# A change to a kernel

A Trainium2 kernel in raw Bass. Each change is traced through the code before it is run; then its result is given, and at the end why.

## The inputs

From the reference program:

~~~python
kernel_name = 'mk_perceiver_d1_seqx_r8_4dff60'
~~~

The reference program's inputs, by name, type and shape:

~~~text
x: float32 [64, 64, 128]
ctx_1024: float32 [64, 128, 128]
L0_xattn_Wq: float32 [128, 128]
L0_xattn_bq: float32 [128]
L0_xattn_Wk: float32 [128, 128]
L0_xattn_bk: float32 [128]
L0_xattn_Wv: float32 [128, 128]
L0_xattn_bv: float32 [128]
L0_xattn_Wo: float32 [128, 128]
L0_xattn_bo: float32 [128]
L0_xattn_gamma: float32 [128]
L0_xattn_beta: float32 [128]
L0_attn_Wq: float32 [128, 128]
L0_attn_bq: float32 [128]
L0_attn_Wk: float32 [128, 128]
L0_attn_bk: float32 [128]
L0_attn_Wv: float32 [128, 128]
L0_attn_bv: float32 [128]
L0_attn_Wo: float32 [128, 128]
L0_attn_bo: float32 [128]
L0_ffn_shared_w1: float32 [512, 128]
L0_ffn_shared_w2: float32 [128, 512]
L0_ffn_experts_w1: float32 [8, 512, 128]
L0_ffn_experts_w2: float32 [8, 128, 512]
L0_ffn_gate_w: float32 [8, 128]
~~~

## The kernel

This version passes the check below. Parts that the changes do not touch are left out, as marked.

~~~python
import numpy as np
import concourse.bass as bass
from concourse import mybir
from contextlib import ExitStack
F32 = mybir.dt.float32
F16 = mybir.dt.float16
BF16 = mybir.dt.bfloat16
U32 = mybir.dt.uint32
I32 = mybir.dt.int32
ALU = mybir.AluOpType
ACT = mybir.ActivationFunctionType
AX = mybir.AxisListType
B, S, SK, D = 64, 64, 128, 128
HEADS = 16
HD = D // HEADS
P = 128
EPS = 1e-5
E, HID = 8, 512
# ... lines 19 to 25 stand in the diff
CB = 4
GROUPS = 4
JH = 4
UNITS = PAIRS * GROUPS
VW = 2 * HD + 1
NE = E + 1
CH = HID // P
# ... lines 33 to 40 stand in the diff
BU = CH // 2
T = B * S
REGION = T + BR
ROW = D + 2
BLOCKS = -(-((2 * T + E * (BR - 1)) // BR) // 8) * 8
LB = 8
N0 = BEFORE * CH
N1 = N0 + BLOCKS * BU
NU = N1 + (FG - BEFORE) * CH
NOWHERE = 1 << 20
ROWS = ["xbq", "xbk", "xbv", "xbo", "abq", "abk", "abv", "abo", "gamma", "beta"]
MATS = ["xWq", "xWk", "xWv", "xWo", "aWq", "aWk", "aWv", "aWo"]
# ... lines 53 to 61 left out
GATE_STEPS = 9
# ... lines 63 to 69 left out
WSCALE = 256.0
# ... lines 71 to 75 left out
def need(eng, sem, value):
    if not isinstance(value, int) or value > 0:
        eng.wait_ge(sem, value)
def perceiver(nc, x, ctx, mats, rows, sw1, sw2, ew1, ew2, gate_w, out):
    es = ExitStack()
    with es:
        def sb(name, shape, dt=F32):
            return es.enter_context(nc.sbuf_tensor(name, shape, dt))
        def sem(name):
            return es.enter_context(nc.semaphore(name))
        attention = ExitStack()
        def asb(name, shape, dt=F32):
            return attention.enter_context(nc.sbuf_tensor(name, shape, dt))
        x_all = sb("x_all", [P, NT, D])
        x2T_hi = sb("x2T_hi", [P, NT * P], F16)
        x2T_lo = sb("x2T_lo", [P, NT * P], F16)
# ... lines 92 to 98 stand in the diff
        minus_half = sb("minus_half", [P, 2])
# ... lines 100 to 106 stand in the diff
        gateT = vec[:, len(ROWS):len(ROWS) + E]
        gate_hi = sb("gate_hi", [P, E], F16)
        gate_lo = sb("gate_lo", [P, E], F16)
        iota8 = sb("iota8", [P, E])
        before = sb("before", [P, P], F16)
        ones16 = sb("ones16", [P, P], F16)
        region = sb("region", [P, E])
        block_no = sb("block_no", [1, BLOCKS + 1])
        block_no_i = sb("block_no_i", [1, BLOCKS + 1], I32)
        fills = sb("fills", [1, T // BR])
        fills_i = sb("fills_i", [1, T // BR], I32)
# ... lines 118 to 123 stand in the diff
        W2_hi = sb("W2_hi", [P, NE * HID], F16)
        W2_lo = sb("W2_lo", [P, NE * HID], F16)
        lg = sb("lg", [P, NT, E])
        top = sb("top", [P, NT, 8])
        idx = sb("idx", [P, NT, 8], U32)
        idxf = sb("idxf", [P, NT, 2])
        g12 = sb("g12", [P, NT, 2])
        gtmp = sb("gtmp", [P, NT])
        chosen = [sb(f"chosen{n}", [P, NT, E], F16) for n in range(2)]
        either = sb("either", [P, NT, E], F16)
        row_at = sb("row_at", [P, NT, E])
        row_pick = sb("row_pick", [P, NT, E])
        row_f = sb("row_f", [P, NT, 2])
        row_no = sb("row_no", [P, 2, NT], U32)
        per_tile = sb("per_tile", [P, 2, E], F16)
        load = sb("load", [1, E])
        fill = sb("fill", [1, E, T // BR])
# ... lines 141 to 156 left out
        mat_in = asb("mat_in", [P, len(MATS), D])
        WT = asb("WT", [P, len(MATS), D])
# ... lines 159 to 169 left out
        V_hi = [asb(f"V_hi{r}", [P, CB * HEADS // 2, VW], F16) for r in range(2)]
        V_lo = [asb(f"V_lo{r}", [P, CB * HEADS // 2, VW], F16) for r in range(2)]
# ... lines 172 to 198 left out
        h32 = [sb(f"h32_{r}", [P, U_N]) for r in range(RING)]
        h_hi = [sb(f"h_hi{r}", [P, U_N], F16) for r in range(RING)]
        h_lo = [sb(f"h_lo{r}", [P, U_N], F16) for r in range(RING)]
        xrow = [sb(f"xrow{r}", [P, BT, ROW]) for r in range(LB)]
# ... lines 203 to 209 stand in the diff
        T_ps = bank[0:2]
        M_ps = bank[2:4]
        PV_ps = bank[4:6]
        X_ps = bank[6:8]
        XB = {n: X_ps[b] for n, _, _, b in MISC}
        W_ps = bank[2:6]
        G_ps = X_ps[0]
# ... lines 217 to 223 stand in the diff
        setup_pe, setup_ev, setup_dve = sem("setup_pe"), sem("setup_ev"), sem("setup_dve")
        mm = {n: sem(f"mm_{n}") for n in SLOT_OF}
        ev = {n: sem(f"ev_{n}") for n in SLOT_OF}
        m_done, max_done = sem("m_done"), sem("max_done")
        t_done, exp_done = sem("t_done"), sem("exp_done")
        v_done, norm_done, norm_step = sem("v_done"), sem("norm_done"), sem("norm_step")
        p_hi_done, p_lo_dve, p_lo_pool = sem("p_hi_done"), sem("p_lo_dve"), sem("p_lo_pool")
        q_ready, k_hi_ready, v_hi_ready = sem("q_ready"), sem("k_hi_ready"), sem("v_hi_ready")
        qm_hi_ready, qlo_full, qm_lo_ready = sem("qm_hi_ready"), sem("qlo_full"), sem("qm_lo_ready")
        LN = ["x", "y", "x1", "x2"]
        stat = {n: sem(f"stat_{n}") for n in LN}
        vpe_done = {n: sem(f"vpe_{n}") for n in LN}
        rstd_done = {n: sem(f"rstd_{n}") for n in LN}
        normed = {n: sem(f"normed_{n}") for n in LN}
        xb_done, yg_done, x1_done, x1b_done = sem("xb_done"), sem("yg_done"), sem("x1_done"), sem("x1b_done")
        x2_done = ev["z"]
        sm_max, nbias_done, p2_done, rrs_done = sem("sm_max"), sem("nbias_done"), sem("p2_done"), sem("rrs_done")
        x2T_hi_done = sem("x2T_hi_done")
        wt_pe, wt_hi, wt_lo = sem("wt_pe"), sem("wt_hi"), sem("wt_lo")
        lg_ev, gate_step, gate_exp = sem("lg_ev"), sem("gate_step"), sem("gate_exp")
        u_done, silu_done, hhi_done, hlo_done = sem("u_done"), sem("silu_done"), sem("hhi_done"), sem("hlo_done")
        d_done, y_done = sem("d_done"), sem("y_done")
        picked, placed, padded = sem("picked"), sem("placed"), sem("padded")
        table, tables_ready = sem("table"), sem("tables_ready")
        row_step, rows_full, block_seen = sem("row_step"), sem("rows_full"), sem("block_seen")
        listed_done = sem("listed_done")
# ... lines 250 to 256 stand in the diff
        x_v = x.rearrange("(t two) s d -> (two s) t d", two=2)
        out_v = out.rearrange("(t two) s d -> (two s) t d", two=2)
        ctx_v = ctx.rearrange("b k d -> k b d")
        def two_tiles(h):
            return slice(2 * h, 2 * h + 2) if isinstance(h, int) else bass.ds(h * 2, 2)
        def one_tile(h, t):
# ... lines 263 to 270 stand in the diff
                step(i * 2 + 1, 1)
            for h in range(HALVES - 2, HALVES + 2):
                step(h, h % 2)
        def beside(h, s):
            return s if isinstance(h, int) and h == PART_STEP else None
        def weights_at(h, s):
            n = h * UNITS + s - WEIGHTS_FROM if isinstance(h, int) else -1
# ... lines 278 to 288 left out
        def low_part(eng, h, s):
            eng.wait_ge(p_hi_done, UNITS * h + s + 1)
            need(eng, v_done, UNITS * h + s - 3)
            eng.tensor_tensor(p_lo[:, s % 4, :], p32[:, s % 2, :], p_hi[:, s % 4, :],
                              ALU.subtract).then_inc(low_of(h, s)[0], 1)
        def bank_free(eng, name, h):
            at = [n for n, *_ in MISC].index(name)
            own = MISC[at][3]
            for back in list(range(at - 1, -1, -1)) + list(range(len(MISC) - 1, at, -1)):
                n, _, rel, b = MISC[back]
                hh = h + rel - (1 if back > at else 0)
                if b == own and runs(n, hh):
                    eng.wait_ge(ev[n], 1 if n in ONCE else (hh + 1) * (2 if n == "z" else 1))
                    return
        def one(n):
# ... lines 304 to 321 stand in the diff
                load(i * 2 + 1, 1)
            for n in range(2 * NE):
                e = n // 2
                w = ((ew1, ew2)[n % 2][e] if e < E else (sw1, sw2)[n % 2])
                need(sp, wt_pe, n - 3)
                sp.dma_start(w_in[:, n % 4, :, :],
                             w.rearrange("(c p) d -> p c d", p=P) if n % 2 == 0 else w.rearrange("d (c h) -> d c h", h=P)
                             ).then_inc(w_loaded[n % 4], 16)
            sp.wait_ge(consts_pool, CONSTS)
            sp.dma_start(listed[E * REGION:E * REGION + BR, :].rearrange("(a p) d -> p a d", p=P),
                         padding[:, :, :]).then_inc(padded, 16)
            sp.wait_ge(tables_ready, 3)
            for e in range(E):
                first = sp.value_load(pad0[0:1, e:e + 1], min_val=0, max_val=E * REGION - BR)
                sp.dma_start(listed[bass.ds(first, BR), :].rearrange("(a p) d -> p a d", p=P),
                             padding[:, :, :]).then_inc(padded, 16)
            sp.wait_ge(padded, 16 * (E + 1))
            sp.wait_ge(listed_done, 16 * 2 * NT)
            def fetch(i):
                for b in range(LB):
                    need(sp, scattered[b % RING], i * (32 * LB // RING) + 32 * (b // RING - 1))
                    first = sp.value_load(row0[0:1, one(i * LB + b)], min_val=0, max_val=E * REGION)
                    sp.dma_start(xrow[b][:, :, :], listed[bass.ds(first, BR), :].rearrange("(a p) d -> p a d", p=P)
                                 ).then_inc(loaded[b], 16)
            fetch(0)
            with sp.Fori(1, BLOCKS // LB) as i:
                fetch(i)
            for r in range(RING):
# ... lines 350 to 359 stand in the diff
                if g >= BEFORE:
                    sp.wait_ge(y_done, BEFORE + BLOCKS + g - BEFORE + 1)
                sp.dma_start(out_v[:, tiles, :], x_all[:, tiles, :]).then_inc(stored, 16)
            sp.wait_ge(stored, 16 * FG)
        @block.gpsimd
        def _(pool):
            pool.dma_start(gate_in[:, :], gate_w).then_inc(gate_loaded, 16)
            pool.memset(ident[:, :], 0.0).then_inc(consts_pool, 1)
            pool.memset(head_sel[:, :, :], 1.0).then_inc(consts_pool, 1)
            pool.memset(causal[:, :], 0.0).then_inc(consts_pool, 1)
            pool.wait_ge(consts_pool, 3)
            pool.affine_select(out=ident[:, :], in_=ident[:, :], compare_op=ALU.not_equal, fill=1.0, base=0,
                               pattern=[[-1, P]], channel_multiplier=1).then_inc(consts_pool, 1)
            pool.affine_select(out=head_sel[:, :, :], in_=head_sel[:, :, :], compare_op=ALU.is_ge, fill=0.0, base=0,
                               pattern=[[-JH * HD, GROUPS], [-HD, JH]], channel_multiplier=1).then_inc(consts_pool, 1)
            pool.affine_select(out=causal[:, :], in_=causal[:, :], compare_op=ALU.is_ge, fill=MASKED, base=0,
                               pattern=[[-1, P]], channel_multiplier=1).then_inc(consts_pool, 1)
            pool.wait_ge(consts_pool, 6)
            pool.affine_select(out=head_sel[:, :, :], in_=head_sel[:, :, :], compare_op=ALU.is_ge, fill=0.0,
                               base=HD - 1, pattern=[[JH * HD, GROUPS], [HD, JH]],
                               channel_multiplier=-1).then_inc(consts_pool, 1)
            pool.wait_ge(consts_pool, 7)
# ... lines 382 to 412 stand in the diff
                need(pool, normed[n], h * 2)
                pool.tensor_tensor(vpe[:, i, :], mv[:, i, :, 1], eps2[:, :], ALU.add).then_inc(vpe_done[n], 1)
                pool.wait_ge(vpe_done[n], h + 1)
                pool.tensor_tensor(rstd[:, i, :], vpe[:, i, :], minus_half[:, :], ALU.pow).then_inc(rstd_done[n], 1)
            def send(part, m):
# ... lines 418 to 423 left out
                pool.indirect_dma_start(out=listed[:, :], out_offset=bass.IndirectOffsetOnAxis(ap=row_no[:, n, t:t + 1], axis=0),
                                        in_=rows_of[:, t, n, :], in_offset=None).then_inc(listed_done, 16)
            sent = [0]
            def step(h, r):
                for s in range(UNITS):
# ... lines 429 to 436 left out
                    if s == 3 and valid(h + 1):
# ... lines 438 to 440 left out
                        pool.tensor_tensor(q_lo[:, :], q32[:, :], q_hi[:, :], ALU.subtract).then_inc(qlo_full, 1)
                        pool.wait_ge(qlo_full, h + 2)
                        need(pool, t_done, UNITS * h)
                        pool.tensor_tensor(qm_lo[1 - r][:, :, :, :],
                                           q_lo[:, :].rearrange("p (b q) -> p b q", q=S).unsqueeze(2).broadcast_to([P, CB, JH, S]),
                                           head_mask[:, :].unsqueeze(1).unsqueeze(3).broadcast_to([P, CB, JH, S]),
                                           ALU.mult).then_inc(qm_lo_ready, 1)
                    if s == 4 and valid(h - 1):
                        root("y", h - 1)
                        pool.wait_ge(normed["y"], (h - 1) * 2 + 2)
                        pool.tensor_tensor(yg[:, :, :], yn[:, :, :],
                                           bcast[:, 2:3, :].broadcast_to([P, 2, D]), ALU.mult).then_inc(yg_done, 1)
# ... lines 453 to 456 left out
                        pool.tensor_tensor(x1[1 - r][:, :, :], yg[:, :, :], xb[:, :, :], ALU.add).then_inc(x1_done, 1)
                    if s == 5 and valid(h - 1):
                        root("x1", h - 1)
                        pool.wait_ge(x1_done, h)
                        pool.tensor_tensor(x1b[1 - r][:, :, :], x1[1 - r][:, :, :],
                                           bcast[:, 1:2, :].broadcast_to([P, 2, D]), ALU.add).then_inc(x1b_done, 1)
                    if s == 0 and valid(h - 3):
                        root("x2", h - 3)
                    if s == 7 and valid(h):
                        pool.wait_ge(x_in, (h + 1) * 16)
# ... lines 467 to 474 stand in the diff
            for m in range(2 * (PARTS[1][1] - PARTS[1][0])):
                send(1, m)
            def scatter(i):
                for b in range(LB):
                    pool.wait_ge(y_done, i * LB + BEFORE + b + 1)
                    need(pool, block_seen, i * LB + b)
                    pool.tensor_tensor(wait_mark[:, :], eps2[:, 0:1], eps2[:, 0:1], ALU.add).then_inc(block_seen, 1)
                    for t in range(BT):
                        pool.indirect_dma_start(out=results[:, :],
                                                out_offset=bass.IndirectOffsetOnAxis(ap=xrow[b][:, t, D:D + 1].bitcast(U32), axis=0),
                                                in_=y_sb[b % RING][:, t, :], in_offset=None,
                                                bounds_check=2 * T - 1, oob_is_err=False).then_inc(scattered[b % RING], 16)
            scatter(0)
# ... lines 488 to 510 stand in the diff
            def weights_hi(n):
                act.wait_ge(wt_pe, n + 1)
                dst = (W1_hi, W2_hi)[n % 2]
                act.activation(dst[:, n // 2 * HID:n // 2 * HID + HID], W_ps[n % 4][:, :], ACT.Copy, scale=WSCALE).then_inc(wt_hi, 1)
            def second_weight(part):
                tiles = slice(*PARTS[part])
                act.wait_ge(gate_step, GATE_STEPS * part + 1)
                act.activation(gtmp[:, tiles], g12[:, tiles, 0], ACT.Exp).then_inc(gate_exp, 1)
            def evacuate(name, h, dst, src, func=ACT.Copy, **kw):
                act.wait_ge(mm[name], h + 1)
                act.activation(dst, src, func, **kw).then_inc(ev[name], 1)
            def step(h, r):
                a, b, c, d = h + 1, h - 1, h - 2, h - 3
                for s in range(UNITS):
# ... lines 525 to 587 left out
                    if s == 6 and valid(d):
                        act.wait_ge(mm["x2T"], d + 1)
                        act.activation(x2T_hi[:, half_cols(d)], XB["x2T"][:, 0:2 * P], ACT.Copy).then_inc(x2T_hi_done, 1)
# ... lines 591 to 597 left out
            def unit(n, k):
                act.wait_ge(u_done, n + 1)
                need(act, hlo_done, n - RING + 1)
                act.activation(h32[k % RING][:, :], U_ps[k % RING][:, :], ACT.Silu, scale=1.0 / WSCALE).then_inc(silu_done, 1)
                act.wait_ge(silu_done, n + 1)
                need(act, d_done, n - RING + 1)
                act.activation(h_hi[k % RING][:, :], h32[k % RING][:, :], ACT.Copy).then_inc(hhi_done, 1)
            def block_in(j, b):
                act.wait_ge(xT_pe, j + 1)
                if not isinstance(j, int) or j > 1:
                    act.wait_ge(u_done, j * BU + (N0 - 2 * BU + BU))
                act.activation(xT_hi[b % 2][:, :], X_ps[b % 2][:, 0:BR], ACT.Copy).then_inc(xT_hi_done, 1)
            def routed(i, end):
                for b in range(LB):
                    for q in range(BU):
# ... lines 613 to 619 stand in the diff
            second_weight(1)
            for n in range(EARLY * CH, N0):
                if n == N0 - BU:
                    block_in(0, 0)
                unit(n, n)
            routed(0, False)
            with act.Fori(1, BLOCKS // LB - 1) as i:
                routed(i, False)
            routed(BLOCKS // LB - 1, True)
            for n in range(N1, NU):
# ... lines 630 to 647 stand in the diff
                dve.memset(scratch[:, 2 * i:2 * i + 1], 0.0)
                for t in range(2):
                    dve.bn_stats(st[:, i, t, :], src[:, t, :]).then_inc(stat[n], 1)
                dve.wait_ge(stat[n], h * 4 + 2)
# ... lines 652 to 654 left out
            def normalise(n, h, src, dst):
                i = LN.index(n)
                dve.wait_ge(rstd_done[n], h + 1)
                dve.wait_ge(stat[n], h * 4 + 4)
                for t in range(2):
                    dve.tensor_scalar(dst[:, t, :], src[:, t, :], mv[:, i, t, 0:1], rstd[:, i, t:t + 1],
                                      ALU.subtract, ALU.mult).then_inc(normed[n], 1)
            def weights_lo(n):
                dve.wait_ge(wt_hi, n + 1)
                part = slice(n // 2 * HID, n // 2 * HID + HID)
                dve.scalar_tensor_tensor((W1_lo, W2_lo)[n % 2][:, part], W_ps[n % 4][:, :], WSCALE, (W1_hi, W2_hi)[n % 2][:, part],
                                         ALU.mult, ALU.subtract).then_inc(wt_lo, 1)
            def route(part, stage):
# ... lines 668 to 670 left out
                base = GATE_STEPS * part
# ... lines 672 to 734 left out
            def step(h, r):
# ... lines 736 to 828 left out
            def unit(n, k):
                dve.wait_ge(hhi_done, n + 1)
                need(dve, d_done, n - RING + 1)
                dve.tensor_tensor(h_lo[k % RING][:, :], h32[k % RING][:, :], h_hi[k % RING][:, :],
                                  ALU.subtract).then_inc(hlo_done, 1)
            def block_in(j, b):
                dve.wait_ge(xT_hi_done, j + 1)
                dve.tensor_tensor(xT_lo[b % 2][:, :], X_ps[b % 2][:, 0:BR], xT_hi[b % 2][:, :],
                                  ALU.subtract).then_inc(xT_lo_done, 1)
            def block_out(i, b):
                dve.wait_ge(d_done, i * (LB * BU) + N0 + b * BU + BU)
                need(dve, scattered[b % RING], i * (32 * LB // RING) + 32 * (b // RING))
                for t in range(BT):
                    last = dve.tensor_scalar(y_sb[b % RING][:, t, :], Y_ps[b % 2][:, t * D:t * D + D],
                                             xrow[b][:, t, D + 1:D + 2], None, ALU.mult)
                last.then_inc(y_done, 1)
            def shared_out(g):
                dve.wait_ge(d_done, (g + 1) * CH if g < BEFORE else N1 + (g - BEFORE + 1) * CH)
                tiles = x_all[:, g * GT:g * GT + GT, :]
# ... lines 848 to 858 stand in the diff
                tiles = x_all[:, g * GT:g * GT + GT, :]
                dve.tensor_tensor(tiles, tiles, buf[:, 0, :, :], ALU.add).then_inc(routed_added, 1)
            def routed(i, first, end):
                for b in range(LB):
                    for q in range(BU):
# ... lines 864 to 870 stand in the diff
                                block_out(i if b else i - 1, (b - 1) % LB)
            def shared_before(first, end):
                for n in range(first, end):
# ... lines 874 to 882 stand in the diff
                route(1, stage)
            dve.wait_ge(table, 1)
            dve.tensor_tensor(fill[:, :, :], load[:, :].unsqueeze(2).broadcast_to([1, E, T // BR]),
                              fills[:, :].unsqueeze(1).broadcast_to([1, E, T // BR]), ALU.is_gt).then_inc(table, 1)
            dve.tensor_tensor(pad0[:, :], load[:, :], region[0:1, :], ALU.add).then_inc(tables_ready, 1)
            dve.wait_ge(table, 2)
            dve.tensor_reduce(nblocks[:, :], fill[:, :, :], AX.X, ALU.add).then_inc(table, 1)
            dve.wait_ge(table, 3)
            dve.tensor_tensor(t88[:, :, :], nblocks[:, :].unsqueeze(1).broadcast_to([1, E, E]), upto[:, :, :],
                              ALU.mult).then_inc(table, 1)
            dve.wait_ge(table, 4)
            dve.tensor_reduce(last_block[:, :], t88[:, :, :], AX.X, ALU.add).then_inc(table, 1)
            dve.wait_ge(table, 5)
            dve.tensor_tensor(passed[:, :, :], block_no[:, :].unsqueeze(2).broadcast_to([1, BLOCKS + 1, E]),
                              last_block[:, :].unsqueeze(1).broadcast_to([1, BLOCKS + 1, E]), ALU.is_ge).then_inc(table, 1)
            dve.wait_ge(table, 6)
            dve.tensor_reduce(b_exp[:, :], passed[:, :, :], AX.X, ALU.add).then_inc(table, 1)
            dve.tensor_tensor(t408[:, :, :], passed[:, :, :], nblocks[:, :].unsqueeze(1).broadcast_to([1, BLOCKS + 1, E]),
                              ALU.mult).then_inc(table, 1)
            dve.wait_ge(table, 8)
            dve.tensor_reduce(b_first[:, :], t408[:, :, :], AX.X, ALU.add).then_inc(table, 1)
            dve.tensor_scalar(w_col[:, :], b_exp[:, :], float(HID), None, ALU.mult).then_inc(tables_ready, 1)
            dve.wait_ge(table, 9)
            dve.tensor_tensor(b_row[:, :], block_no[:, :], b_first[:, :], ALU.subtract).then_inc(table, 1)
            dve.wait_ge(table, 10)
            dve.tensor_scalar(b_first[:, :], b_exp[:, :], float(REGION), None, ALU.mult).then_inc(table, 1)
            dve.wait_ge(table, 11)
            dve.scalar_tensor_tensor(b_row[:, :], b_row[:, :], float(BR), b_first[:, :], ALU.mult, ALU.add).then_inc(table, 1)
            dve.wait_ge(table, 12)
            dve.tensor_scalar(row0[:, :], b_row[:, :], float(E * REGION), None, ALU.min).then_inc(tables_ready, 1)
            shared_before(EARLY * CH, N0)
            routed(0, True, False)
# ... lines 915 to 927 stand in the diff
            shared_out(FG - 1)
# ... lines 929 to 956 stand in the diff
                x = XB[name]
                if name == "xnT":
                    pe.wait_ge(normed["x"], 2 * h + 2)
                    for t in range(2):
                        last = pe.transpose(x[:, t * P:t * P + P], xn[:, t, :], ident[:, :])
                if name == "ctxT":
                    pe.wait_ge(ctx_loaded, 16 * h + 16)
                    for b in range(CB):
                        last = pe.transpose(x[:, b * P:b * P + P], ctx_in[:, parity["a"], b, :], ident[:, :])
# ... lines 966 to 1049 left out
            def step(h, r):
# ... lines 1051 to 1138 left out
            def shared_up(n):
                g, c = (n // CH) if n < N0 else BEFORE + (n - N1) // CH, n % CH
                tokens = slice(g * GT * P, (g + 1) * GT * P)
                up(n, n, lambda _: slice(E * HID + c * P, E * HID + c * P + P), (x2T_hi[:, tokens], x2T_lo[:, tokens]), U_N)
# ... lines 1143 to 1147 left out
            def block_rows(j, b, i):
                need(pe, xT_lo_done, j - 1)
                pe.wait_ge(loaded[b % LB], (i + b // LB) * 16 + 16)
                for t in range(BT):
                    last = pe.transpose(X_ps[b % 2][:, t * P:t * P + P], xrow[b % LB][:, t, 0:D], ident[:, :])
                last.then_inc(xT_pe, 1)
            def weights_of(j):
                return pe.value_load(w_col[0:1, one(j)], min_val=0, max_val=E * HID)
            def routed_up(i, b, q, col):
                j = i * LB + b
                if q == 0:
                    pe.wait_ge(xT_hi_done, j + 1)
                    pe.wait_ge(xT_lo_done, j + 1)
                up(i * (LB * BU) + N0 + b * BU + q, b * BU + q, lambda c: bass.ds(col + (q * BU + c) * P, P),
                   (xT_hi[b % 2][:, :], xT_lo[b % 2][:, :]), BR)
            def routed_down(i, b, q, col):
                if q == 0:
                    pe.wait_ge(y_done, i * LB + BEFORE + b - 1)
# ... lines 1166 to 1204 stand in the diff
            for name in ("x2T", "x1T", "z"):
                pe.wait_ge(ev[name], HALVES)
# ... lines 1207 to 1219 stand in the diff
          "aWq": "L0_attn_Wq", "aWk": "L0_attn_Wk", "aWv": "L0_attn_Wv", "aWo": "L0_attn_Wo",
          "xbq": "L0_xattn_bq", "xbk": "L0_xattn_bk", "xbv": "L0_xattn_bv", "xbo": "L0_xattn_bo",
          "abq": "L0_attn_bq", "abk": "L0_attn_bk", "abv": "L0_attn_bv", "abo": "L0_attn_bo",
          "gamma": "L0_xattn_gamma", "beta": "L0_xattn_beta"}
# ... lines 1224 to 1238 left out
~~~

## The check

Each version is built for the chip and then run in the instruction-level simulator with its race detector on. The run must end, and the outputs must be finite and agree with the reference within bounds. A version can fail by a data race, a semaphore race, a deadlock, NaN or inf, wrong values, a read of memory that it has not written, or a refusal by the build. The simulator fills memory that was never written with NaN and refuses most reads of bytes that still belong to an earlier tile.

## Change 1, to the kernel above

~~~diff
--- before.py
+++ after.py
@@ -19,7 +19,7 @@
 XSCALE = float(HD) ** -0.5
 ASCALE = float(D) ** -0.5
 MASKED = -1e30
-CONSTS = 57
+CONSTS = 56
 NT = B * S // P
 HALVES = 16
 PAIRS = 2
@@ -33,8 +33,9 @@
 RING = 4
 GT = 4
 FG = NT // GT
+AHEAD = 3
 EARLY = 3
-BEFORE = 4
+BEFORE = 6
 BT = 2
 BR = BT * P
 U_N = GT * P
@@ -92,7 +93,6 @@
         rows_of = sb("rows_of", [P, NT, 2, ROW])
         ident = sb("ident", [P, P])
         neg_ident = sb("neg_ident", [P, P], BF16)
-        ones_row = sb("ones_row", [1, P])
         head_sel = sb("head_sel", [P, GROUPS, JH])
         head_mask = sb("head_mask", [P, JH])
         causal = sb("causal", [P, P])
@@ -100,7 +100,6 @@
         eps2 = sb("eps2", [P, 2])
         scratch = sb("scratch", [P, 8])
         row_in = sb("row_in", [len(ROWS), D])
-        row1 = sb("row1", [1, 4, D])
         vec = sb("vec", [P, len(ROWS) + E])
         bcast = sb("bcast", [P, 4, D])
         gate_in = sb("gate_in", [E, D])
@@ -118,6 +117,7 @@
         upto = sb("upto", [1, E, E])
         padding = sb("padding", [P, BT, ROW])
         wait_mark = sb("wait_mark", [P, 1])
+        table_mark = sb("table_mark", [P, 1])
         w_in = sb("w_in", [P, 4, CH, P])
         W1_hi = sb("W1_hi", [P, NE * HID], F16)
         W1_lo = sb("W1_lo", [P, NE * HID], F16)
@@ -203,7 +203,7 @@
         xT_hi = [sb(f"xT_hi{r}", [P, BR], F16) for r in range(2)]
         xT_lo = [sb(f"xT_lo{r}", [P, BR], F16) for r in range(2)]
         y_sb = [sb(f"y_sb{r}", [P, BT, D]) for r in range(RING)]
-        yt = [sb(f"yt{r}", [P, 2, GT, D]) for r in range(2)]
+        yt = [sb(f"yt{g}", [P, 2, GT, D]) for g in range(FG)]
         listed = nc.dram_tensor("listed", (E * REGION + BR, ROW), F32).ap()
         results = nc.dram_tensor("results", (2 * T, D), F32).ap()
         bank = [es.enter_context(nc.psum_tensor(f"bank{n}", [P, 512], F32)) for n in range(8)]
@@ -217,7 +217,8 @@
         U_ps = bank[0:4]
         Y_ps = bank[4:6]
         R_ps = X_ps[0]
-        mats_in, rows_in, x_in, ctx_loaded = sem("mats_in"), sem("rows_in"), sem("x_in"), sem("ctx_loaded")
+        x_mats_in, a_mats_in = sem("x_mats_in"), sem("a_mats_in")
+        rows_in, x_in, ctx_loaded = sem("rows_in"), sem("x_in"), sem("ctx_loaded")
         w_loaded = [sem(f"w_loaded{r}") for r in range(4)]
         gate_loaded, gate_split = sem("gate_loaded"), sem("gate_split")
         consts, consts_pool = sem("consts"), sem("consts_pool")
@@ -250,7 +251,7 @@
         loaded = [sem(f"loaded{r}") for r in range(LB)]
         xT_pe, xT_hi_done, xT_lo_done = sem("xT_pe"), sem("xT_hi_done"), sem("xT_lo_done")
         scattered = [sem(f"scattered{r}") for r in range(RING)]
-        yt_loaded = [sem(f"yt_loaded{r}") for r in range(2)]
+        yt_loaded = [sem(f"yt_loaded{g}") for g in range(FG)]
         yt_summed, odd_summed, routed_added = sem("yt_summed"), sem("odd_summed"), sem("routed_added")
         stored = sem("stored")
         block = es.enter_context(nc.Block())
@@ -263,8 +264,10 @@
             return slice(2 * h + t, 2 * h + t + 1) if isinstance(h, int) else bass.ds(h * 2 + t, 1)
         def half_cols(h):
             return slice(2 * P * h, 2 * P * (h + 1)) if isinstance(h, int) else bass.ds(h * (2 * P), 2 * P)
-        def most_steps(eng, step):
+        def most_steps(eng, step, setup):
             for h in range(-2, 4):
+                if h == 0:
+                    setup()
                 step(h, h % 2)
             with eng.Fori(2, (HALVES - 2) // 2) as i:
                 step(i * 2, 0)
@@ -304,18 +307,27 @@
             return slice(n, n + 1) if isinstance(n, int) else bass.ds(n, 1)
         @block.sync
         def _(sp):
-            for n, m in enumerate(mats):
-                sp.dma_start(mat_in[:, n, :], m).then_inc(mats_in, 16)
-            def load(h, r):
+            def load_mats(first, sem_):
+                for n in range(first, first + 4):
+                    sp.dma_start(mat_in[:, n, :], mats[n]).then_inc(sem_, 16)
+            def load_x(h):
                 tiles = two_tiles(h)
-                batches = slice(CB * h, CB * h + CB) if isinstance(h, int) else bass.ds(h * CB, CB)
                 need(sp, x_in, 16 * h)
                 sp.dma_start(x_all[:, tiles, :], x_v[:, tiles, :]).then_inc(x_in, 16)
+            def load_ctx(h, r):
+                batches = slice(CB * h, CB * h + CB) if isinstance(h, int) else bass.ds(h * CB, CB)
                 need(sp, mm["ctxT"], h - 1)
                 need(sp, ctx_loaded, 16 * h)
                 sp.dma_start(ctx_in[:, r, :, :],
                              ctx_v[:, batches, :]).then_inc(ctx_loaded, 16)
-            load(0, 0)
+            def load(h, r):
+                load_x(h)
+                load_ctx(h, r)
+            load_x(0)
+            load_mats(0, x_mats_in)
+            load_ctx(0, 0)
+            sp.wait_ge(rows_in, 16 * len(ROWS))
+            load_mats(4, a_mats_in)
             load(1, 1)
             with sp.Fori(1, HALVES // 2) as i:
                 load(i * 2, 0)
@@ -350,10 +362,8 @@
                 sp.wait_ge(scattered[r], 32 * (BLOCKS // RING))
             res = results.rearrange("(n t p) d -> p n t d", p=P, n=2)
             for g in range(FG):
-                if g >= 2:
-                    sp.wait_ge(routed_added, g - 1)
                 for n in range(2):
-                    sp.dma_start(yt[g % 2][:, n, :, :], res[:, n, g * GT:g * GT + GT, :]).then_inc(yt_loaded[g % 2], 16)
+                    sp.dma_start(yt[g][:, n, :, :], res[:, n, g * GT:g * GT + GT, :]).then_inc(yt_loaded[g], 16)
             for g in range(FG):
                 tiles = slice(g * GT, g * GT + GT)
                 sp.wait_ge(routed_added, g + 1)
@@ -382,31 +392,7 @@
             pool.memset(causal[S:P, 0:S], MASKED).then_inc(consts_pool, 1)
             pool.wait_ge(consts_pool, 8)
             pool.memset(minus_half[:, :], -0.5).then_inc(consts_pool, 1)
-            pool.memset(ones_row[:, :], 1.0).then_inc(consts_pool, 1)
             pool.memset(eps2[:, :], EPS).then_inc(consts_pool, 1)
-            for r in range(2):
-                pool.memset(V_hi[r][:, :, 2 * HD:VW], 1.0).then_inc(consts_pool, 1)
-                pool.memset(V_lo[r][:, :, 2 * HD:VW], 0.0).then_inc(consts_pool, 1)
-            for e in range(E):
-                pool.memset(iota8[:, e:e + 1], float(e)).then_inc(consts_pool, 1)
-                pool.memset(region[:, e:e + 1], float(e * REGION)).then_inc(consts_pool, 1)
-                pool.memset(upto[:, e, 0:e + 1], 1.0).then_inc(consts_pool, 1)
-                if e < E - 1:
-                    pool.memset(upto[:, e, e + 1:E], 0.0).then_inc(consts_pool, 1)
-            pool.memset(ones16[:, :], 1.0).then_inc(consts_pool, 1)
-            pool.memset(padding[:, :, :], 0.0).then_inc(consts_pool, 1)
-            pool.memset(before[:, :], 1.0).then_inc(consts_pool, 1)
-            pool.iota(block_no_i[:, :], pattern=[[1, BLOCKS + 1]], base=0, channel_multiplier=0).then_inc(consts_pool, 1)
-            pool.iota(fills_i[:, :], pattern=[[BR, T // BR]], base=0, channel_multiplier=0).then_inc(consts_pool, 1)
-            for n in range(2):
-                pool.iota(rows_of[:, :, n, D:D + 1].bitcast(I32), pattern=[[P, NT], [0, 1]], base=n * T,
-                          channel_multiplier=1).then_inc(consts_pool, 1)
-            pool.wait_ge(consts_pool, CONSTS - 4)
-            pool.affine_select(out=before[:, :], in_=before[:, :], compare_op=ALU.is_gt, fill=0.0, base=0,
-                               pattern=[[1, P]], channel_multiplier=-1).then_inc(consts_pool, 1)
-            pool.memset(padding[:, :, D:D + 1].bitcast(I32), NOWHERE).then_inc(consts_pool, 1)
-            pool.tensor_copy(block_no[:, :], block_no_i[:, :]).then_inc(consts_pool, 1)
-            pool.tensor_copy(fills[:, :], fills_i[:, :]).then_inc(consts_pool, 1)
             def root(n, h):
                 i = LN.index(n)
                 pool.wait_ge(stat[n], h * 4 + 4)
@@ -467,8 +453,33 @@
                         need(pool, x1_done, h)
                         pool.tensor_tensor(xb[:, :, :], x_all[:, two_tiles(h), :],
                                            bcast[:, 3:4, :].broadcast_to([P, 2, D]), ALU.add).then_inc(xb_done, 1)
-            pool.wait_ge(setup_dve, 3)
-            most_steps(pool, step)
+            def setup():
+                for r in range(2):
+                    pool.memset(V_hi[r][:, :, 2 * HD:VW], 1.0).then_inc(consts_pool, 1)
+                    pool.memset(V_lo[r][:, :, 2 * HD:VW], 0.0).then_inc(consts_pool, 1)
+                for e in range(E):
+                    pool.memset(iota8[:, e:e + 1], float(e)).then_inc(consts_pool, 1)
+                    pool.memset(region[:, e:e + 1], float(e * REGION)).then_inc(consts_pool, 1)
+                    pool.memset(upto[:, e, 0:e + 1], 1.0).then_inc(consts_pool, 1)
+                    if e < E - 1:
+                        pool.memset(upto[:, e, e + 1:E], 0.0).then_inc(consts_pool, 1)
+                pool.memset(ones16[:, :], 1.0).then_inc(consts_pool, 1)
+                pool.memset(padding[:, :, :], 0.0).then_inc(consts_pool, 1)
+                pool.memset(before[:, :], 1.0).then_inc(consts_pool, 1)
+                pool.iota(block_no_i[:, :], pattern=[[1, BLOCKS + 1]], base=0, channel_multiplier=0).then_inc(consts_pool, 1)
+                pool.iota(fills_i[:, :], pattern=[[BR, T // BR]], base=0, channel_multiplier=0).then_inc(consts_pool, 1)
+                for n in range(2):
+                    pool.iota(rows_of[:, :, n, D:D + 1].bitcast(I32), pattern=[[P, NT], [0, 1]], base=n * T,
+                              channel_multiplier=1).then_inc(consts_pool, 1)
+                pool.wait_ge(consts_pool, CONSTS - 4)
+                pool.affine_select(out=before[:, :], in_=before[:, :], compare_op=ALU.is_gt, fill=0.0, base=0,
+                                   pattern=[[1, P]], channel_multiplier=-1).then_inc(consts_pool, 1)
+                pool.memset(padding[:, :, D:D + 1].bitcast(I32), NOWHERE).then_inc(consts_pool, 1)
+                pool.tensor_copy(block_no[:, :], block_no_i[:, :]).then_inc(consts_pool, 1)
+                pool.tensor_copy(fills[:, :], fills_i[:, :]).then_inc(consts_pool, 1)
+                pool.wait_ge(setup_dve, 3)
+            pool.wait_ge(setup_dve, 1)
+            most_steps(pool, step, setup)
             step(HALVES + 2, 0)
             for m in range(sent[0], 2 * (PARTS[0][1] - PARTS[0][0])):
                 send(0, m)
@@ -488,23 +499,25 @@
             with pool.Fori(1, BLOCKS // LB) as i:
                 scatter(i)
             for g in range(0, FG, 2):
-                pool.wait_ge(yt_loaded[0], 32 * (g // 2 + 1))
-                pool.tensor_tensor(yt[0][:, 0, :, :], yt[0][:, 0, :, :], yt[0][:, 1, :, :],
+                pool.wait_ge(yt_loaded[g], 32)
+                pool.tensor_tensor(yt[g][:, 0, :, :], yt[g][:, 0, :, :], yt[g][:, 1, :, :],
                                    ALU.add).then_inc(yt_summed, 1)
         @block.scalar
         def _(act):
             for n, v in enumerate(rows):
                 act.dma_start(row_in[n:n + 1, :], v.rearrange("(a n) -> a n", a=1)).then_inc(rows_in, 16)
-            for n, name in enumerate(("xbo", "abo", "gamma", "beta")):
-                act.dma_start(row1[:, n, :], rows[ROWS.index(name)].rearrange("(a n) -> a n", a=1)).then_inc(rows_in, 16)
-            for n in range(2):
-                act.wait_ge(setup_pe, n + 1)
-                act.activation(WT[:, 4 * n:4 * n + 4, :], X_ps[n][:, :], ACT.Copy).then_inc(setup_ev, 1)
-            act.wait_ge(setup_pe, 3)
-            act.activation(vec[:, :], X_ps[0][:, 0:len(ROWS) + E], ACT.Copy).then_inc(setup_ev, 1)
-            act.wait_ge(setup_pe, 4)
-            act.activation(bcast[:, :, :], X_ps[1][:, :], ACT.Copy).then_inc(setup_ev, 1)
-            act.wait_ge(setup_ev, 3)
+            act.wait_ge(consts_pool, 10)
+            act.activation(table_mark[:, :], eps2[:, 0:1], ACT.Exp)
+            act.wait_ge(setup_pe, 1)
+            act.activation(WT[:, 0:4, :], T_ps[0][:, :], ACT.Copy).then_inc(setup_ev, 1)
+            act.wait_ge(setup_pe, 2)
+            act.activation(vec[:, :], T_ps[1][:, 0:len(ROWS) + E], ACT.Copy).then_inc(setup_ev, 1)
+            act.wait_ge(setup_ev, 2)
+            def setup():
+                act.wait_ge(setup_pe, 3)
+                act.activation(WT[:, 4:8, :], T_ps[0][:, :], ACT.Copy).then_inc(setup_ev, 1)
+                act.wait_ge(setup_pe, 4)
+                act.activation(bcast[:, :, :], T_ps[1][:, :], ACT.Copy).then_inc(setup_ev, 1)
             def col(name):
                 n = ROWS.index(name)
                 return vec[:, n:n + 1]
@@ -613,7 +626,7 @@
                         if q == 0 and not (end and b == LB - 1):
                             block_in(i * LB + b + 1, b + 1)
                         unit(i * (LB * BU) + N0 + b * BU + q, b * BU + q)
-            most_steps(act, step)
+            most_steps(act, step, setup)
             for n in range(EARLY * CH):
                 unit(n, n)
             step(HALVES + 2, 0)
@@ -630,18 +643,20 @@
                 unit(n, n)
         @block.vector
         def _(dve):
-            dve.wait_ge(consts_pool, CONSTS)
+            dve.wait_ge(consts_pool, 7)
             dve.tensor_reduce(head_mask[:, :], head_sel[:, :, :].rearrange("p a j -> p j a"), AX.X,
                               ALU.add).then_inc(setup_dve, 1)
             dve.tensor_scalar(neg_ident[:, :], ident[:, :], -1.0, None, ALU.mult).then_inc(setup_dve, 1)
-            dve.wait_ge(setup_ev, 3)
-            dve.tensor_scalar(gate_hi[:, :], gateT, WSCALE, None, ALU.mult).then_inc(gate_split, 1)
-            dve.wait_ge(gate_split, 1)
-            dve.scalar_tensor_tensor(gate_lo[:, :], gateT, WSCALE, gate_hi[:, :], ALU.mult, ALU.subtract).then_inc(gate_split, 1)
-            dve.wait_ge(setup_ev, 4)
-            dve.wait_ge(setup_pe, 5)
-            dve.tensor_tensor(bcast[:, 0:2, :], bcast[:, 0:2, :],
-                              X_ps[0][:, 0:2 * D].rearrange("p (n d) -> p n d", d=D), ALU.add).then_inc(setup_dve, 1)
+            def setup():
+                dve.wait_ge(consts_pool, CONSTS)
+                dve.wait_ge(setup_ev, 2)
+                dve.tensor_scalar(gate_hi[:, :], gateT, WSCALE, None, ALU.mult).then_inc(gate_split, 1)
+                dve.wait_ge(gate_split, 1)
+                dve.scalar_tensor_tensor(gate_lo[:, :], gateT, WSCALE, gate_hi[:, :], ALU.mult, ALU.subtract).then_inc(gate_split, 1)
+                dve.wait_ge(setup_ev, 4)
+                dve.wait_ge(setup_pe, 5)
+                dve.tensor_tensor(bcast[:, 0:2, :], bcast[:, 0:2, :],
+                                  PV_ps[0][:, 0:2 * D].rearrange("p (n d) -> p n d", d=D), ALU.add).then_inc(setup_dve, 1)
             def statistics(n, h, src):
                 i = LN.index(n)
                 need(dve, normed[n], h * 2)
@@ -848,11 +863,11 @@
                 dve.scalar_tensor_tensor(tiles, Y_ps[g % 2][:, :].rearrange("p (t d) -> p t d", d=D), 1.0 / WSCALE, tiles,
                                          ALU.mult, ALU.add).then_inc(y_done, 1)
             def routed_in(g):
-                buf = yt[g % 2]
+                buf = yt[g]
                 if g % 2 == 0:
                     dve.wait_ge(yt_summed, g // 2 + 1)
                 else:
-                    dve.wait_ge(yt_loaded[1], 32 * (g // 2 + 1))
+                    dve.wait_ge(yt_loaded[g], 32)
                     dve.tensor_tensor(buf[:, 0, :, :], buf[:, 0, :, :], buf[:, 1, :, :], ALU.add).then_inc(odd_summed, 1)
                     dve.wait_ge(odd_summed, g // 2 + 1)
                 dve.wait_ge(y_done, g + 1 + (BLOCKS if g >= BEFORE else 0))
@@ -864,7 +879,7 @@
                         if q == 0 and not (end and b == LB - 1):
                             block_in(i * LB + b + 1, b + 1)
                         unit(i * (LB * BU) + N0 + b * BU + q, b * BU + q)
-                        if q == 0:
+                        if q == BU - 1:
                             if first and b == 0:
                                 shared_out(BEFORE - 1)
                             else:
@@ -874,9 +889,9 @@
                     if n == N0 - BU:
                         block_in(0, 0)
                     unit(n, n)
-                    if n % CH == 0 and n > 0:
+                    if n % CH == 1 and n > 1:
                         shared_out(n // CH - 1)
-            most_steps(dve, step)
+            most_steps(dve, step, setup)
             shared_before(0, EARLY * CH)
             step(HALVES + 2, 0)
             for stage in range(6):
@@ -915,13 +930,12 @@
             with dve.Fori(1, BLOCKS // LB - 1) as i:
                 routed(i, False, False)
             routed(BLOCKS // LB - 1, False, True)
-            adds = {N1 + CH + 1: (0,), N1 + CH + 2: (1,), N1 + CH + 3: (2,), N1 + 2 * CH: (3,), N1 + 2 * CH + 1: (4,),
-                    N1 + 2 * CH + 2: (5,), N1 + 3 * CH + 1: (6,)}
+            adds = {N1 + CH + 1: (0,), N1 + CH + 2: (1, 2), N1 + CH + 3: (3, 4, 5, 6)}
             for n in range(N1, NU):
                 unit(n, n)
-                if n == N1:
+                if n == N1 + 1:
                     block_out(BLOCKS // LB - 1, LB - 1)
-                elif (n - N1) % CH == 0:
+                elif (n - N1) % CH == 1:
                     shared_out(BEFORE + (n - N1) // CH - 1)
                 for g in adds.get(n, ()):
                     routed_in(g)
@@ -929,28 +943,37 @@
             routed_in(FG - 1)
         @block.tensor
         def _(pe):
-            pe.wait_ge(consts_pool, CONSTS)
-            pe.wait_ge(mats_in, 16 * len(MATS))
-            for n in range(2):
+            pe.wait_ge(consts_pool, 4)
+            pe.wait_ge(x_mats_in, 16 * 4)
+            for m in range(4):
+                last = pe.transpose(T_ps[0][:, m * P:m * P + P], mat_in[:, m, :], ident[:, :])
+            last.then_inc(setup_pe, 1)
+            pe.wait_ge(rows_in, 16 * len(ROWS))
+            pe.wait_ge(gate_loaded, 16)
+            nv = len(ROWS)
+            pe.transpose(T_ps[1][:, 0:nv], row_in[:, :], ident[0:nv, 0:nv])
+            pe.transpose(T_ps[1][:, nv:nv + E], gate_in[:, :], ident[0:E, 0:E]).then_inc(setup_pe, 1)
+            def setup():
+                pe.wait_ge(consts_pool, CONSTS)
+                pe.wait_ge(a_mats_in, 16 * 4)
+                pe.wait_ge(setup_ev, 1)
                 for m in range(4):
-                    last = pe.transpose(X_ps[n][:, m * P:m * P + P], mat_in[:, 4 * n + m, :], ident[:, :])
+                    last = pe.transpose(T_ps[0][:, m * P:m * P + P], mat_in[:, 4 + m, :], ident[:, :])
                 last.then_inc(setup_pe, 1)
-            pe.wait_ge(rows_in, 16 * (len(ROWS) + 4))
-            pe.wait_ge(gate_loaded, 16)
-            pe.wait_ge(setup_ev, 1)
-            nv = len(ROWS)
-            pe.transpose(X_ps[0][:, 0:nv], row_in[:, :], ident[0:nv, 0:nv])
-            pe.transpose(X_ps[0][:, nv:nv + E], gate_in[:, :], ident[0:E, 0:E]).then_inc(setup_pe, 1)
-            pe.wait_ge(setup_ev, 2)
-            pe.matmul(X_ps[1][:, :], ones_row[:, :], row1[:, :, :], start=True, stop=True).then_inc(setup_pe, 1)
-            pe.wait_ge(setup_ev, 3)
-            for n, (bv, wo) in enumerate((("xbv", "xWo"), ("abv", "aWo"))):
-                c = ROWS.index(bv)
-                last = pe.matmul(X_ps[0][:, n * D:n * D + D], vec[:, c:c + 1].broadcast_to([P, P]),
-                                 WT[:, MATS.index(wo), :], start=True, stop=True)
-            last.then_inc(setup_pe, 1)
-            pe.wait_ge(setup_ev, 4)
-            pe.wait_ge(setup_dve, 3)
+                pe.wait_ge(setup_ev, 2)
+                for n, name in enumerate(("xbo", "abo", "gamma", "beta")):
+                    r = ROWS.index(name)
+                    last = pe.matmul(T_ps[1][:, n * D:n * D + D], ident[0:nv, r:r + 1].broadcast_to([nv, P]), row_in[:, :],
+                                     start=True, stop=True)
+                last.then_inc(setup_pe, 1)
+                pe.wait_ge(setup_ev, 3)
+                for n, (bv, wo) in enumerate((("xbv", "xWo"), ("abv", "aWo"))):
+                    c = ROWS.index(bv)
+                    last = pe.matmul(PV_ps[0][:, n * D:n * D + D], vec[:, c:c + 1].broadcast_to([P, P]),
+                                     WT[:, MATS.index(wo), :], start=True, stop=True)
+                last.then_inc(setup_pe, 1)
+                pe.wait_ge(setup_ev, 4)
+                pe.wait_ge(setup_dve, 3)
             def W(name):
                 return WT[:, MATS.index(name), :]
             def shared_bank(name, h):
@@ -1166,39 +1189,39 @@
                 down(i * (LB * BU) + N0 + b * BU + q, b * BU + q, lambda c: bass.ds(col + (q * BU + c) * P, P),
                      Y_ps[b % 2], BR, q == 0, q == BU - 1)
             def routed(i, end):
-                col = weights_of(i * LB)
-                for b in range(LB):
-                    final = end and b == LB - 1
-                    ahead = None if final else weights_of(i * LB + b + 1)
-                    for q in range(BU):
-                        if q == 0 and not (end and b >= LB - 2):
-                            block_rows(i * LB + b + 2, b + 2, i)
-                        if final:
-                            shared_up(N1 + q)
-                        else:
-                            routed_up(i, b + 1, q, ahead)
-                        routed_down(i, b, q, col)
-                    col = ahead
+                for m in range(LB * BU):
+                    b, q = (m + AHEAD) // BU, (m + AHEAD) % BU
+                    if q == 0 and not (end and b >= LB):
+                        col[i * LB + b] = weights_of(i * LB + b)
+                    if q == 0 and not (end and b + 1 >= LB):
+                        block_rows(i * LB + b + 1, b + 1, i)
+                    if end and b >= LB:
+                        shared_up(N1 + m + AHEAD - LB * BU)
+                    else:
+                        routed_up(i, b, q, col[i * LB + b])
+                    routed_down(i, m // BU, m % BU, col[i * LB + m // BU])
             def shared_before(first, end):
                 for n in range(first, end):
-                    if n == N0 - 2 * BU:
+                    m = n + AHEAD - N0
+                    if m == -BU:
                         pe.wait_ge(table, 1)
                         pe.wait_ge(ev["rank"], 2)
-                        block_rows(0, 0, 0)
-                    if n == N0 - BU:
-                        block_rows(1, 1, 0)
-                    if n < N0 - BU:
-                        shared_up(n + BU)
+                    if m >= -BU and m % BU == 0:
+                        block_rows(m // BU + 1, m // BU + 1, 0)
+                    if m < 0:
+                        shared_up(n + AHEAD)
                     else:
-                        if n == N0 - BU:
+                        if m == 0:
                             pe.wait_ge(tables_ready, 2)
-                            ahead = weights_of(0)
-                        routed_up(0, 0, n - (N0 - BU), ahead)
+                        if m % BU == 0:
+                            col[m // BU] = weights_of(m // BU)
+                        routed_up(0, m // BU, m % BU, col[m // BU])
                     shared_down(n)
-            most_steps(pe, step)
+            col = {}
+            most_steps(pe, step, setup)
             pe.wait_ge(exp_done, UNITS * HALVES)
             pe.wait_ge(wt_lo, 2 * NE)
-            for n in range(BU):
+            for n in range(AHEAD):
                 shared_up(n)
             shared_before(0, EARLY * CH)
             step(HALVES + 2, 0)
@@ -1207,13 +1230,11 @@
             logits(1)
             ranks(1)
             shared_before(EARLY * CH, N0)
-            routed(0, False)
-            with pe.Fori(1, BLOCKS // LB - 1) as i:
-                routed(i, False)
-            routed(BLOCKS // LB - 1, True)
+            for i in range(BLOCKS // LB):
+                routed(i, i == BLOCKS // LB - 1)
             for n in range(N1, NU):
-                if n + BU < NU:
-                    shared_up(n + BU)
+                if n + AHEAD < NU:
+                    shared_up(n + AHEAD)
                 shared_down(n)
     return nc
 _NAMES = {"xWq": "L0_xattn_Wq", "xWk": "L0_xattn_Wk", "xWv": "L0_xattn_Wv", "xWo": "L0_xattn_Wo",
~~~

### Trace

1. The diff, hunk by hunk.
 - `CONSTS` goes from 57 to 56, `AHEAD = 3` is new, and `BEFORE` goes from 4 to 6.
 - `ones_row` and `row1` go, and `table_mark` comes.
 - `yt` and `yt_loaded` become one per group (8 each).
 - `mats_in` splits into `x_mats_in` and `a_mats_in`.
 - `most_steps` calls `setup()` before step 0.
 - SP reorders its loads and drops the `routed_added` wait before the yt loads.
 - Pool defers most constants to `setup`, and waits `setup_dve` 1 instead of 3 before the steps.
 - Act evacuates setup from `T_ps` and warms Exp on `eps2`.
 - DVE waits `consts_pool` 7 first and does the rest in `setup`.
 - DVE moves `shared_out`, `block_out` and the `adds` table.
 - PE setup uses `T_ps` and `PV_ps[0]`, and the routed loop is unrolled three units ahead with a `col` dictionary.

2. Constant count. The first eight increments are three memsets, three selects, one select and the causal memset. `minus_half` is 9 and `eps2` is 10. V adds 4 (14), the expert loop adds 24+7 (45), three memsets reach 48, and four iotas reach 52. `CONSTS - 4` is 52, and the last four give 56. The count agrees.

3. Setup on PE, Act and DVE. `T_ps[0]` is rewritten after `setup_ev` 1 and `T_ps[1]` after 2. The bias matmul into `PV_ps[0]` follows `setup_ev` 3, so `WT[:, 4:8]` and `vec` are ready. The new lhsT, `ident[0:nv, r:r + 1].broadcast_to([nv, P])`, selects row r of `row_in`, giving [128,128] per name and 512 columns in one bank. `row_in` is covered by `rows_in` 160. PE then waits `setup_ev` 4 and `setup_dve` 3 before step 0. The banks close.

4. Can setup deadlock? Pool fills constants to 56 before its `setup_dve` 3 wait. DVE waits 56, then `setup_ev` 4 and `setup_pe` 5. PE and Act need only each other and 56. On the SP side, `rows_in` comes from Act's first DMAs. No printed cycle appears. The bodies of steps -2 and -1 are largely left out.

5. Routed numbers: BLOCKS=40, N0=24, N1=104, NU=112. In `shared_before`, n=19 gives m=-2 and rows(0). n=21 gives m=0, rows(1), `col[0]` and up 24. n=23 gives m=2, rows(2), `col[1]` and up 26. In `routed(0)`, m=0 is block 1 q=1 and uses `col[1]`; m=1 loads `col[2]` and rows(3); m=15 is b=9, q=0 and loads `col[9]`. For i=1, m=0 is block 9 q=1, which finds `col[9]`. For i=4, m=9 issues rows(39), and m=13, 14, 15 call `shared_up` 104, 105, 106; the tail starts at 107. No unit is skipped or repeated.

6. Does the later `block_out` stall PE? Block j's down waits `y_done` >= j+5, met by block j-2, which DVE finishes after unit 24+2j-1. PE has already issued that up, three units ahead. For j=0 the value is 5, from `shared_out(4)` at n=21, needing `d_done` 20. For j=2's `block_in`, Act needs `u_done` 26 and DVE passes `shared_out(5)` with `d_done` 24; both were issued earlier. The ring of four holds, and Y banks alternate correctly because BEFORE is even.

7. Tail. `block_out(39)` follows unit 105 and `shared_out(6)` unit 109. `routed_in(6)` at 111 needs `y_done` 47, already reached. Each `yt_loaded[g]` receives exactly 32, from two DMAs. SP starts them after every `scattered` count, so fresh buffers need no reuse wait. Space grows by 24 KiB less 2.5 KiB in the later phase; the total cannot be formed from the printed lines.

8. Register use in the unrolled PE loop: 40 `value_load` results stay in `col`. The builder's limit is not stated, so nothing follows.

9. Early readers, now that the 57-count wait is gone. Act reads `eps2` after `act.wait_ge(consts_pool, 10)`. PE reads `ident` after 4, DVE reads `head_sel` and `ident` after 7. `head_mask` reaches Pool through `setup_dve` 1. `V_hi` ones columns, `causal` and `bcast` precede step 0 and are covered by 56 or `setup_dve` 3.

10. Does Pool's own read of `eps2` keep an order? `root` does `pool.tensor_tensor(vpe[:, i, :], mv[:, i, :, 1], eps2[:, :], ALU.add)`. The writer is `pool.memset(eps2[:, :], EPS)`, increment 10. Formerly `pool.wait_ge(setup_dve, 3)` followed DVE's wait on all 57, so the memset's completion was known. Now Pool waits `setup_dve` 1, which follows only `consts_pool` 7, then `stat["x"]` from DVE. Increment 10 is not behind either printed wait.

11. Is queue order enough? The Trainium skill's GPSIMD page says a completion semaphore gates only what waits on it, though each core keeps its own 16 partitions, so this read would see its own core's bytes on the chip. The detector judges recorded order, and this code waits even for same-engine pairs: `vpe_done` before the `pow`, `block_seen` before rewriting `wait_mark`. `minus_half` is closed by `vpe_done`, since that add is later on Pool; `eps2` is not.

12. A side path: Act passes 10 before `setup_ev` 1, so anything DVE learns from an Act evacuation before statistics of half 0 would order it. Printed DVE code has no such wait before `setup`; lines 736 to 828 and 429 to 436 are left out, and a root("x", 0) before step 0 is implied by steps starting at -2.

13. Similarly PE's first reads of `WT[:, 0:4]` have no printed wait on `setup_ev`; an Act evacuation in `ev` would order them, but its lines are left out.

14. Weighing: indices, ring values and banks hold; no deadlock shows. The open place is the `eps2` read in the first `root`, whose ordering wait was weakened from 3 to 1. The forecast is a data race there, with real doubt from the hidden step bodies.

Verdict before the run: it fails with a data race (chance of passing: 45 in 100).

### Result

The version failed with a data race.

~~~text
RaceCondition: Single-core race (core 0)
READ(eps2) without proper synchronization with prior op WRITE(eps2) which is Pool instruction #16, but this READ is only synchronized with Pool instructions through #14.
Prior Instruction I-629 :  PL Memset out=[dt.float32@eps2_set:[[2, 128], [1, 2]]] mode=Const constant=925353388  update:S[consts_pool]++1
Current Instruction I-632 :  PL TensorTensor wait:S[stat_x]>=4 out=[dt.float32@vpe_set:[[8, 128], [1, 2]]] in=[dt.float32@mv_set+1:[[16, 128], [2, 2]], dt.float32@eps2_set:[[2, 128], [1, 2]]] op=AluOpType.add  update:S[vpe_x]++1
~~~

## Trying a fix

Steps 10 and 11 found this: `root` for x reads `eps2` (#632) knowing Pool only through #14, while memset #16 gives increment 10. Pool must wait for 10 before the steps. Step 13's PE likewise lost its wait on `setup_ev`; requiring 2 there covers `WT[:, 0:4]` and `vec`.

~~~diff
--- before.py
+++ after.py
@@ -480,4 +480,5 @@
                 pool.wait_ge(setup_dve, 3)
             pool.wait_ge(setup_dve, 1)
+            pool.wait_ge(consts_pool, 10)
             most_steps(pool, step, setup)
             step(HALVES + 2, 0)
@@ -1219,4 +1220,5 @@
                     shared_down(n)
             col = {}
+            pe.wait_ge(setup_ev, 2)
             most_steps(pe, step, setup)
             pe.wait_ge(exp_done, UNITS * HALVES)
~~~

Increment 10 is the `eps2` memset, and nothing adds to `consts_pool` before Pool's `setup`, so the new wait closes both `eps2` and `minus_half` and can be met. Act reaches `setup_ev` 2 with only `setup_pe` 2 and `consts_pool` 10, so the PE wait makes no cycle. The risk is a second fault in the left-out step bodies, or in the register or space use of the unrolled PE loop. Chance of passing: 77 in 100.

The patched version passed the check.

The run confirms that the patched version passes; it was not run on a chip. Pool's wait for 10 cures the fault. PE's wait rests on left-out lines, may be more order than needed, was not tested alone, and holds PE until Act's first two evacuations. In the cause, "(#632)" should be I-632. In the forecast, "nothing adds to `consts_pool` before Pool's `setup`" holds only after the tenth increment.

## Why change 1 failed

The rule that decides, from the message, is that the checker wants a synchronised predecessor even when both instructions are Pool's. Before the change DVE reached `setup_dve` 3 only after `dve.wait_ge(consts_pool, CONSTS)`, and Pool's wait on it covered every constant. The GPSIMD skill page calls stale only a read of partitions that a different core wrote; here all operands start at partition 0, so by that page only the checker objects.

The trace in hindsight. Step 10 decided it, and step 11 added that queue order does not satisfy the detector. That view was an inference from the code's style, and step 12 rested on left-out lines; the message settles both, since no hidden wait ordered the read.

One sentence of step 4 was too narrow: besides Act and the 56, PE's setup also waits for `a_mats_in`, which SP's loads meet after `rows_in`, and for `setup_dve` 3, which DVE gives after `setup_pe` 5, which PE has posted by then, so its finding of no cycle stands. The recounts hold: 56 constants, N0=24, N1=104, NU=112, `y_done` 47, 24 KiB added against 2.5 KiB removed.

The patched version closes the doubts on space and on the 40 `value_load` results as far as build and simulator go. It does not settle step 13: with PE's own wait on `setup_ev` 2 in place, its pass does not show whether a left-out wait already ordered `WT[:, 0:4]`.

To carry over. When startup waits are split so that early steps run before the full constant count, list each constant those steps read and find a wait that covers its write, through its own increment or a later one that is ordered after it. For this checker that includes constants that the same Pool queue wrote.
